# Splitting the last token chunk of the final expert into two column halves, across the down projection, the weighted sum and the output stores

A Trainium2 kernel in raw Bass, reviewed for correctness before it was run.

## The reference

~~~python
import numpy as np
import jax
import jax.numpy as jnp
def _softmax(x, axis=-1):
    return jax.nn.softmax(x, axis=axis)
def _gelu(x):
    return jax.nn.gelu(x, approximate=True)
def _silu(x):
    return jax.nn.silu(x)
def _sigmoid(x):
    return jax.nn.sigmoid(x)
def _layernorm(x, axis=-1, eps=1e-05):
    m = jnp.mean(x, axis=axis, keepdims=True)
    v = jnp.var(x, axis=axis, keepdims=True)
    return (x - m) / jnp.sqrt(v + eps)
def _scatter_add(tgt, idx, src, axis=0):
    return tgt.at[idx].add(src)
def _segment_sum(src, seg, n):
    return jax.ops.segment_sum(src, seg, n)
kernel_name = 'mk_decoder_preln_d1_seqx_r8_ec0aa5'
def setup_inputs(seed: int=0):
    np.random.seed(seed)
    _w = jnp.asarray
    def _rec_inputs():
        import jax
        import jax.numpy as jnp
        _rk = jax.random.key(seed)
        x = -0.000125 + 0.9999 * jax.random.normal(jax.random.fold_in(_rk, 1), (2, 256, 256), jnp.float32)
        _lenS = 256 - jax.random.randint(jax.random.fold_in(_rk, 7), (2,), 0, max(1, 256 // 4) + 1, jnp.int32)
        _lenS2 = 512 - jax.random.randint(jax.random.fold_in(_rk, 8), (2,), 0, max(1, 512 // 4) + 1, jnp.int32)
        _ctx_2048P = jax.random.normal(jax.random.fold_in(_rk, 11), (2, 16, 256), jnp.float32)
        _ctx_2048c = jax.random.dirichlet(jax.random.fold_in(_rk, 511), 0.3 * jnp.ones((16,), jnp.float32), (2, 512))
        _ctx_2048t = jnp.einsum('bsk,bkd->bsd', _ctx_2048c, _ctx_2048P)
        _ctx_2048t = _ctx_2048t * jax.lax.rsqrt(jnp.mean(jnp.square(_ctx_2048t)) + 1e-12) * 0.953939
        ctx_2048 = -0.000514642 + 1.00011 * (_ctx_2048t + 0.3 * jax.random.normal(jax.random.fold_in(_rk, 611), (2, 512, 256), jnp.float32))
        _validS = jnp.arange(256)[None, :] < _lenS[:, None]
        _validS2 = jnp.arange(512)[None, :] < _lenS2[:, None]
        _causal = jnp.tril(jnp.ones((256, 256), dtype=bool))
        mask_BxS2_bk0 = jnp.logical_not(jnp.broadcast_to(_validS2[:, :], (2, 512)))
        return (x, ctx_2048, mask_BxS2_bk0)
    x, ctx_2048, mask_BxS2_bk0 = _rec_inputs()
    def _L0_attn_setup():
        import jax, jax.numpy as jnp
        import numpy as np
        N_HEADS = 16
        key = jax.random.key(seed)
        ks = jax.random.split(key, 9)
        B, S, D = (2, 256, 256)
        s = 0.02
        return {'X': jax.random.normal(ks[0], (B, S, D), jnp.float32), 'Wq': jax.random.normal(ks[1], (D, D), jnp.float32) * s, 'bq': jax.random.normal(ks[2], (D,), jnp.float32) * s, 'Wk': jax.random.normal(ks[3], (D, D), jnp.float32) * s, 'bk': jax.random.normal(ks[4], (D,), jnp.float32) * s, 'Wv': jax.random.normal(ks[5], (D, D), jnp.float32) * s, 'bv': jax.random.normal(ks[6], (D,), jnp.float32) * s, 'Wo': jax.random.normal(ks[7], (D, D), jnp.float32) * s, 'bo': jax.random.normal(ks[8], (D,), jnp.float32) * s}
    _L0_attn_all = _L0_attn_setup()
    _L0_attn_in = {k: v for k, v in _L0_attn_all.items() if k in ('Wq', 'bq', 'Wk', 'bk', 'Wv', 'bv', 'Wo', 'bo')}
    del _L0_attn_all
    def _L0_xattn_setup():
        import jax, jax.numpy as jnp
        import numpy as np
        key = jax.random.key(seed)
        k1, k2, k3 = jax.random.split(key, 3)
        B, S, D, M = (8, 256, 256, 128)
        hidden_states = jax.random.normal(k1, (B, S, D), dtype=jnp.float32)
        memory_tokens = jax.random.normal(k2, (B, M, D), dtype=jnp.float32)
        memory_mask = jax.random.randint(k3, (B, M), 0, 2).astype(jnp.bool_)
        return {'hidden_states': hidden_states, 'memory_tokens': memory_tokens, 'memory_mask': memory_mask}
    _L0_xattn_all = _L0_xattn_setup()
    _L0_xattn_in = {k: v for k, v in _L0_xattn_all.items() if k in ()}
    del _L0_xattn_all
    def _L0_ffn_setup():
        import jax, jax.numpy as jnp
        import numpy as np
        ALPHA = 1.702
        LIMIT = 7.0
        TOP_K = 4
        B, S, H = (1, 128, 256)
        E, D = (16, 256)
        key = jax.random.key(seed)
        ks = jax.random.split(key, 7)
        s = 0.02
        return {'hidden_states': jax.random.normal(ks[0], (B, S, H), dtype=jnp.float32), 'router_weight': jax.random.normal(ks[1], (E, H), dtype=jnp.float32) * s, 'router_bias': jax.random.normal(ks[2], (E,), dtype=jnp.float32) * s, 'gate_up_proj': jax.random.normal(ks[3], (E, H, 2 * D), dtype=jnp.float32) * s, 'gate_up_proj_bias': jax.random.normal(ks[4], (E, 2 * D), dtype=jnp.float32) * s, 'down_proj': jax.random.normal(ks[5], (E, D, H), dtype=jnp.float32) * s, 'down_proj_bias': jax.random.normal(ks[6], (E, H), dtype=jnp.float32) * s}
    _L0_ffn_all = _L0_ffn_setup()
    _L0_ffn_in = {k: v for k, v in _L0_ffn_all.items() if k in ('router_weight', 'router_bias', 'gate_up_proj', 'gate_up_proj_bias', 'down_proj', 'down_proj_bias')}
    del _L0_ffn_all
    return {'x': x, 'ctx_2048': ctx_2048, 'mask_BxS2_bk0': mask_BxS2_bk0, 'L0_attn_Wq': _L0_attn_in['Wq'], 'L0_attn_bq': _L0_attn_in['bq'], 'L0_attn_Wk': _L0_attn_in['Wk'], 'L0_attn_bk': _L0_attn_in['bk'], 'L0_attn_Wv': _L0_attn_in['Wv'], 'L0_attn_bv': _L0_attn_in['bv'], 'L0_attn_Wo': _L0_attn_in['Wo'], 'L0_attn_bo': _L0_attn_in['bo'], 'L0_ffn_router_weight': _L0_ffn_in['router_weight'], 'L0_ffn_router_bias': _L0_ffn_in['router_bias'], 'L0_ffn_gate_up_proj': _L0_ffn_in['gate_up_proj'], 'L0_ffn_gate_up_proj_bias': _L0_ffn_in['gate_up_proj_bias'], 'L0_ffn_down_proj': _L0_ffn_in['down_proj'], 'L0_ffn_down_proj_bias': _L0_ffn_in['down_proj_bias']}
def reference(x, ctx_2048, mask_BxS2_bk0, L0_attn_Wq, L0_attn_bq, L0_attn_Wk, L0_attn_bk, L0_attn_Wv, L0_attn_bv, L0_attn_Wo, L0_attn_bo, L0_ffn_router_weight, L0_ffn_router_bias, L0_ffn_gate_up_proj, L0_ffn_gate_up_proj_bias, L0_ffn_down_proj, L0_ffn_down_proj_bias):
    import jax
    import jax.numpy as jnp
    def _L0_attn_ref(X, Wq, bq, Wk, bk, Wv, bv, Wo, bo):
        import jax, jax.numpy as jnp
        import numpy as np
        N_HEADS = 16
        B, S, D = X.shape
        H = N_HEADS
        d_head = D // H
        scale = jnp.asarray(1.0 / np.sqrt(np.sqrt(d_head)), X.dtype)
        Q = (X @ Wq.T + bq).reshape(B, S, H, d_head) * scale
        K = (X @ Wk.T + bk).reshape(B, S, H, d_head) * scale
        V = (X @ Wv.T + bv).reshape(B, S, H, d_head)
        scores = jnp.einsum('bqhd,bkhd->bhqk', Q, K)
        causal = jnp.tril(jnp.ones((S, S), bool))
        scores = jnp.where(causal[None, None], scores, -jnp.inf)
        attn = jax.nn.softmax(scores.astype(jnp.float32), axis=-1).astype(X.dtype)
        out = jnp.einsum('bhqk,bkhd->bqhd', attn, V).reshape(B, S, D)
        return out @ Wo.T + bo
    def _L0_xattn_ref(hidden_states, memory_tokens, memory_mask):
        import jax, jax.numpy as jnp
        import numpy as np
        B, S, D = hidden_states.shape
        scale = 1.0 / jnp.sqrt(jnp.asarray(D, hidden_states.dtype))
        scores = jnp.einsum('bsd,bmd->bsm', hidden_states, memory_tokens) * scale
        neg_inf = jnp.asarray(-1e+30, scores.dtype)
        scores = jnp.where(memory_mask[:, None, :], scores, neg_inf)
        attn = jax.nn.softmax(scores, axis=-1)
        readout = jnp.einsum('bsm,bmd->bsd', attn, memory_tokens)
        valid_b = jnp.any(memory_mask, axis=-1)
        out = jnp.where(valid_b[:, None, None], readout, jnp.zeros_like(readout))
        return out
    def _L0_ffn_ref(hidden_states, router_weight, router_bias, gate_up_proj, gate_up_proj_bias, down_proj, down_proj_bias):
        import jax, jax.numpy as jnp
        import numpy as np
        ALPHA = 1.702
        LIMIT = 7.0
        TOP_K = 4
        B, S, H = (1, 128, 256)
        E, D = (16, 256)
        batch, seq, hdim = hidden_states.shape
        x = hidden_states.reshape(-1, hdim)
        T = x.shape[0]
        logits = x @ router_weight.T + router_bias
        top_val, top_idx = jax.lax.top_k(logits, TOP_K)
        top_val = jax.nn.softmax(top_val, axis=-1)
        router_scores = jnp.zeros_like(logits).at[jnp.arange(T)[:, None], top_idx].set(top_val)
        gate_up = jnp.einsum('th,ehd->etd', x, gate_up_proj) + gate_up_proj_bias[:, None, :]
        gate = gate_up[..., ::2]
        up = gate_up[..., 1::2]
        gate = jnp.minimum(gate, LIMIT)
        up = jnp.clip(up, -LIMIT, LIMIT)
        glu = gate * jax.nn.sigmoid(gate * ALPHA)
        out = jnp.einsum('etd,edh->eth', (up + 1.0) * glu, down_proj) + down_proj_bias[:, None, :]
        out = out * router_scores.T[:, :, None]
        out = out.sum(axis=0)
        return out.reshape(batch, seq, hdim)
    x = x + _L0_attn_ref(_layernorm(x, axis=-1), L0_attn_Wq, L0_attn_bq, L0_attn_Wk, L0_attn_bk, L0_attn_Wv, L0_attn_bv, L0_attn_Wo, L0_attn_bo)
    x = x + _L0_xattn_ref(_layernorm(x, axis=-1), ctx_2048, mask_BxS2_bk0)
    x = x + _L0_ffn_ref(_layernorm(x, axis=-1), L0_ffn_router_weight, L0_ffn_router_bias, L0_ffn_gate_up_proj, L0_ffn_gate_up_proj_bias, L0_ffn_down_proj, L0_ffn_down_proj_bias)
    return x
_drawn_inputs = setup_inputs
def setup_inputs(seed=0):
    import zlib
    import numpy as np
    out = dict(_drawn_inputs(seed))
    spreads = {}
    factors = {'L0_attn_Wq': 8.0,
     'L0_attn_bq': 8.0,
     'L0_attn_Wk': 8.0,
     'L0_attn_bk': 64.0,
     'L0_attn_Wv': 3.89,
     'L0_attn_bv': 8.0,
     'L0_attn_Wo': 3.657,
     'L0_attn_bo': 3.177,
     'L0_ffn_router_bias': 8.0,
     'L0_ffn_gate_up_proj_bias': 43.906,
     'L0_ffn_down_proj_bias': 6.436,
     'L0_ffn_gate_up_proj': 3.075,
     'L0_ffn_down_proj': 2.695}
    for name, (base, spread) in spreads.items():
        noise = np.random.default_rng([zlib.crc32(name.encode()), seed]).standard_normal(out[name].shape)
        drawn = base * np.exp(spread * noise) if base else spread * noise
        out[name] = jnp.asarray(drawn.astype(out[name].dtype))
    for name, factor in factors.items():
        out[name] = (out[name] * factor).astype(out[name].dtype)
    return out
~~~

## The kernel before

This version passed the check below.

Parts that the change does not touch are left out, as marked.

~~~python
import math
from contextlib import ExitStack
import concourse.bass as bass
from concourse import mybir
F32 = mybir.dt.float32
F32R = mybir.dt.float32r
BF16 = mybir.dt.bfloat16
U8 = mybir.dt.uint8
ALU = mybir.AluOpType
ACT = mybir.ActivationFunctionType
AX = mybir.AxisListType
P = 128
B, S, D = 2, 256, 256
M = 512
H, DH = 16, 16
E, F = 16, 256
TOP_K = 4
T = B * S
NC = T // P
QC = S // P
KD = D // P
KM = M // P
HG = 4
NG = H // HG
G8 = P // DH
BLK = 3
HP = 32
EPS = 1e-5
ALPHA, LIMIT = 1.702, 7.0
GLU_MAX = LIMIT / (1.0 + math.exp(-ALPHA * LIMIT))
NEG = -1e30
HUGE = 3e38
GU = 2 * F * KD
DW = D * KD
ROWS3 = 2 * 32 + E
def decoder_layer(nc, x_d, ctx_d, ctxT_d, wqkv_d, wo_d, params_d, rows_d, mask_d, dbias_d, we_d, out_d):
    ctx = ExitStack()
    with ctx:
        def sb(name, shape, dt=F32):
            return ctx.enter_context(nc.sbuf_tensor(name, shape, dt))
        def sem(name):
            return ctx.enter_context(nc.semaphore(name))
        PS = ctx.enter_context(nc.psum_tensor("PS", [P, 8, 512], F32))
        first_use = ExitStack()
        x = first_use.enter_context(nc.sbuf_tensor("x", [P, NC, D], F32))
        ctxT = first_use.enter_context(nc.sbuf_tensor("ctxT", [P, B * KD, M], F32))
        wqkv = first_use.enter_context(nc.sbuf_tensor("wqkv", [P, 3, KD, D], F32))
# ... lines 48 to 121 left out
        erec = sb("erec", [P, NC])
        score = sb("score", [P, NC, E])
        score3 = sb("score3", [P, NC, ROWS3])
        scoreT = sb("scoreT", [ROWS3, T], F32R)
        XH = sb("XH", [P, KD, T], F32R)
        XL = sb("XL", [P, KD, T], F32R)
# ... lines 128 to 131 left out
        HH = [sb(f"HH{i}", [P, KD, T], F32R) for i in range(2)]
        HL = [sb(f"HL{i}", [P, KD, T], F32R) for i in range(2)]
# ... lines 134 to 141 left out
        cth, ctl = [keys_high0[:, :, :], keys_high1[:, :, :]], [keys_low[:, b * KD:(b + 1) * KD, :] for b in range(B)]
        glu, upc, hid = (pt_flat[:, i * KD * T:(i + 1) * KD * T].rearrange("p (m t) -> p m t", m=KD) for i in range(3))
        acc = x3
        qkv_in = [sem(f"w{n}_in") for n in "qkv"]
        x_in = [sem(f"x_in{c}") for c in range(NC)]
# ... lines 147 to 166 left out
        router_high, router_low = sem("router_high"), sem("router_low")
        cth_done, ctl_done = sem("cth_done"), sem("ctl_done")
        yh_done, yl_done = sem("yh_done"), sem("yl_done")
        xs_done, xbias_done, xexp_done, xpT_done = sem("xs_done"), sem("xbias_done"), sem("xexp_done"), sem("xpT_done")
        xpt_done, xav_done, x3_done = sem("xpt_done"), sem("xav_done"), sem("x3_done")
        xh_done, xl_done = sem("xh_done"), sem("xl_done")
        kh_done, kl_done, qh_done, ql_done = (sem(n) for n in ("kh_done", "kl_done", "qh_done", "ql_done"))
        logit_ps, dlog_done, elog_done, score_done = sem("logit_ps"), sem("dlog_done"), sem("elog_done"), sem("score_done")
        scoreT_ps, scoreT_done, dbias_ps = sem("scoreT_ps"), sem("scoreT_done"), sem("dbias_ps")
        whg_done, wlg_done, whd_done, wld_done = sem("whg_done"), sem("wlg_done"), sem("whd_done"), sem("wld_done")
        gu_done, glu_done, up_done, upc_done = (sem(n) for n in ("gu_done", "glu_done", "up_done", "upc_done"))
        hid_done, hh_done, hl_done, y_done, acc_done = (
            sem(n) for n in ("hid_done", "hh_done", "hl_done", "y_done", "acc_done"))
        out_done = sem("out_done")
        dbias_zero, dbias_split, score3_zero, score_parts = (sem(n) for n in ("dbias_zero", "dbias_split", "score3_zero", "score_parts"))
        XS_BANK, XT_BANK, XV_BANK = (7, 2, 4, 5), (3, 4, 6, 3), (1, 2, 4, 5)
        NV = 2 * B * NG
        Q_BANK = (2, 7)
        TAIL = 2 * NG + 3
        block = ctx.enter_context(nc.Block())
        def wait(eng, s, value):
            if not isinstance(value, int) or value > 0:
                eng.wait_ge(s, value)
        LAST = E - 1
        LAST_BANK = (6, 6, 7, 0)
        PARTS = [(b, m) for b in range(B) for m in range(KD)]
        def all_experts(eng, body, last):
            for e in (0, 1):
                body(e, e, 0)
            with eng.Fori(1, E // 2 - 1) as pair:
                for slot in (0, 1):
                    body(pair * 2 + slot, slot, pair)
            body(LAST - 1, 0, LAST // 2)
            last()
        xv = x_d.rearrange("b (c p) d -> p (b c) d", p=P)
        ov = out_d.rearrange("b (c p) d -> p (b c) d", p=P)
        @block.sync
        def _(sp):
            for c in (0, 2):
                sp.dma_start(x[:, c, :], xv[:, c, :]).then_inc(x_in[c], 16)
            for j in (1, 0, 2):
                sp.dma_start(wqkv[:, j], wqkv_d[:, j]).then_inc(qkv_in[j], 16)
            sp.dma_start(rows[:, :], rows_d.rearrange("(a n) -> a n", a=1).to_broadcast([P, 2 * D + E])).then_inc(row_in, 16)
            for e in range(2):
                sp.dma_start(raw_g[e][:, :], we_d[e, :, 0:GU]).then_inc(raw_g_in[e], 16)
                sp.dma_start(raw_w[e][:, :], we_d[e, :, GU:]).then_inc(raw_w_in[e], 16)
            sp.dma_start(wo[:, :, :], wo_d).then_inc(wo_in, 16)
            sp.dma_start(mask8[:, :], mask_d.rearrange("(a n) -> a n", a=1).to_broadcast([P, B * M])).then_inc(mask_in, 16)
            sp.dma_start(ctxT[:, :, :], ctxT_d).then_inc(ctxT_in, 16)
            sp.dma_start(ctx_sb[:, :, :], ctx_d.rearrange("b (c p) d -> p (b c) d", p=P)).then_inc(ctx_in, 16)
            sp.wait_ge(dbias_zero, 1)
            for block in range(3):
                sp.dma_start(dbias[block * 32:block * 32 + E, :], dbias_d).then_inc(dbias_in, 16)
            with sp.Fori(1, E // 2) as pair:
                for slot in (0, 1):
                    sp.wait_ge(wlg_done, pair * 2 + slot - 1)
                    expert = we_d[bass.ts(pair * 2 + slot, 1)].rearrange("e p n -> p (e n)")
                    sp.dma_start(raw_g[slot][:, :], expert[:, 0:GU]).then_inc(raw_g_in[slot], 16)
                    sp.wait_ge(wld_done, pair * 2 + slot - 1)
                    sp.dma_start(raw_w[slot][:, :], expert[:, GU:]).then_inc(raw_w_in[slot], 16)
            for c in range(NC):
                sp.wait_ge(acc_done, NC * E + c + 1)
                sp.dma_start(ov[:, c, :], acc[:, c, :]).then_inc(out_done, 16)
            sp.wait_ge(out_done, 16 * NC)
        @block.gpsimd
        def _(pool):
            step = [0]
            def link(ins):
                step[0] += 1
                ins.then_inc(const_step, 1)
                pool.wait_ge(const_step, step[0])
            g = nc.gpsimd
            g.memset(warm[:, :], 0.0).then_inc(warm_done, 1)
            g.memset(half[:, :], -0.5)
            g.memset(eps[:, :], EPS).then_inc(eps_done, 1)
            link(g.memset(ident[:, :], 0.0))
            g.affine_select(out=ident[:, :], in_=ident[:, :], compare_op=ALU.not_equal, fill=1.0, base=0,
                            pattern=[[-1, P]], channel_multiplier=1).then_inc(ident_done, 1)
            link(g.memset(headmask[:, :], -DH ** -0.25))
            link(g.affine_select(out=headmask[:, :], in_=headmask[:, :], compare_op=ALU.is_ge, fill=0.0, base=0,
                                 pattern=[[-DH, G8]], channel_multiplier=1))
            g.affine_select(out=headmask[:, :], in_=headmask[:, :], compare_op=ALU.is_ge, fill=0.0, base=DH - 1,
                            pattern=[[DH, G8]], channel_multiplier=-1).then_inc(mask_done, 1)
            link(g.memset(causal[:, :], 0.0))
            for cols in (slice(0, P), slice(2 * P, BLK * P)):
                g.affine_select(out=causal[:, cols], in_=causal[:, cols], compare_op=ALU.is_ge, fill=-NEG, base=0,
                                pattern=[[-1, P]], channel_multiplier=1).then_inc(causal_done, 1)
            g.memset(ones_f[:, :], 1.0)
# ... lines 255 to 259 left out
            def rstds(n):
                chunks = slice((n - 1) % B * QC, (n - 1) % B * QC + QC)
                pool.wait_ge(stat_done, n + 2)
                g.tensor_tensor(rstd[:, chunks], ve[:, chunks], half[:, chunks], ALU.pow).then_inc(rstd_done, 1)
            def add_output_bias():
                pool.wait_ge(row_in, 16)
                for c in range(NC):
                    pool.wait_ge(x_in[c], 16)
                    i = g.tensor_tensor(xb[:, c, :], x[:, c, :], bo_b, ALU.add)
                i.then_inc(xb_done, 1)
            def low_projection(j):
# ... lines 271 to 284 left out
            def low_down(e, slot):
                wait(pool, whd_done, e + 1)
                wait(pool, y_done, (e - 1) * 2)
                g.tensor_tensor(WLd[slot][:, :, :].rearrange("p k d -> p (k d)"), raw_w[slot][:, :],
                                WHd[slot][:, :, :].rearrange("p k d -> p (k d)").bitcast(F32), ALU.subtract
# ... lines 290 to 293 left out
            def masks():
# ... lines 295 to 301 left out
                for b in range(B):
                    g.tensor_scalar(pen[:, b * M:(b + 1) * M], pen[:, b * M:(b + 1) * M], valid[:, b:b + 1], -NEG,
                                    ALU.subtract, ALU.mult).then_inc(pen_done, 1)
            def split_router():
                pool.wait_ge(param_in, 16)
# ... lines 307 to 339 left out
            pool.wait_ge(dbias_split, 1)
            g.tensor_scalar(dbias_high[:, :], dbias_high[:, :].bitcast(F32), low_rows[:, 0:1], None, ALU.mult).then_inc(dbias_split, 1)
            pool.wait_ge(dbias_split, 2)
            g.tensor_tensor(dbias3[:, :], dbias[:, :], dbias_high[:, :].bitcast(F32), ALU.add).then_inc(dbias_split, 1)
            rstds(2)
            rstds(3)
# ... lines 346 to 355 left out
        def _(act):
# ... lines 357 to 386 left out
            def high_down(e, slot, pair):
                act.wait_ge(raw_w_in[slot], pair * 16 + 16)
                wait(act, y_done, (e - 1) * 2)
                a.activation(WHd[slot][:, :, :].rearrange("p k d -> p (k d)"), raw_w[slot][:, :], ACT.Copy
                             ).then_inc(whd_done, 1)
# ... lines 392 to 427 left out
            for v in range(NV + 2):
                if v == 2:
                    high_queries(1)
                if v == NV - 1:
                    high_tokens(7, 4, slice(0, S), yh_done)
                if v < NV:
                    exps(v)
# ... lines 435 to 453 left out
                if v == TAIL:
                    act.wait_ge(lnT_done, 3)
                    a.activation(attT[:, :, 0:S], turned(7, slice(0, S)), ACT.Copy).then_inc(attT_done[0], 1)
                if v == NV:
                    context_exp(0)
# ... lines 459 to 466 left out
            context_take(1)
            high_tokens(7, 7, slice(S, S + P), yh_done)
            high_tokens(3, 8, slice(S + P, T), yh_done)
            context_exp(2)
            context_exp(3)
            act.wait_ge(xs_done, 2)
            context_take(2)
            context_take(3)
            high_tokens(0, 9, slice(0, S), xh_done)
            a.preload_act_table_set("gelu_apprx_sigmoid_and_others")
            act.wait_ge(xs_done, NC)
            high_tokens(6, 10, slice(S, S + P), xh_done)
            high_tokens(4, 11, slice(S + P, T), xh_done)
            act.wait_ge(dlog_done, 1)
            a.activation(elog[:, :, :], dlog[:, :, :], ACT.Tanh, scale=0.125).then_inc(elog_done, 1)
            def expert(e, slot, pair):
# ... lines 483 to 490 left out
                def high(m):
                    act.wait_ge(hid_done, e * 2 + (m + 1))
                    wait(act, y_done, (e - 1) * 2)
                    a.activation(HH[slot][:, m, :], hid[:, m, :], ACT.Copy).then_inc(hh_done, 1)
                take(0)
                take(1)
                high(0)
                high(1)
                if isinstance(e, int) and e == 0:
                    act.wait_ge(scoreT_ps, 1)
                    a.activation(scoreT[:, :], PS[0:ROWS3, 6, :], ACT.Copy).then_inc(scoreT_done, 1)
                if not isinstance(e, int) or e + 2 < E:
                    high_gate_up(e + 2, slot, pair + 1)
                if not isinstance(e, int) or e + 1 < LAST:
                    high_down(e + 1, 1 - slot, pair + slot)
            def last():
                def take(b, m):
                    half_ = slice(b * S, (b + 1) * S)
                    act.wait_ge(gu_done, LAST * 4 + 2 * m + 1)
                    act.wait_ge(hid_done, LAST * KD)
                    a.activation(glu[:, m, half_], PS[:, 2 * m, half_], ACT.Gelu_apprx_sigmoid, bias=gub[:, LAST, 0, m:m + 1]
                                 ).then_inc(glu_done, 1)
                    act.wait_ge(gu_done, LAST * 4 + 2 * m + 2)
                    a.activation(upc[:, m, half_], PS[:, 2 * m + 1, half_], ACT.Identity, bias=bup1[:, LAST, m:m + 1]
                                 ).then_inc(up_done, 1)
                for b in range(B):
                    for m in range(KD):
                        take(b, m)
            all_experts(act, expert, last)
        @block.vector
        def _(dve):
            v_ = nc.vector
            step = [0]
            def link(ins):
                step[0] += 1
                ins.then_inc(dve_step, 1)
                dve.wait_ge(dve_step, step[0])
            def row_stats(src, c):
                v_.bn_stats(stats[:, c, :], src[:, c, :]).then_inc(bn_done, 1)
            def variances(n, chunks):
                dve.wait_ge(bn_done, NC + n * QC)
                for c in chunks:
                    i = v_.bn_aggr(mv[:, c, :], stats[:, c, :])
                link(i)
                cs = slice(chunks[0], chunks[-1] + 1)
                v_.tensor_scalar(ve[:, cs], mv[:, cs, 1], EPS, None, ALU.add).then_inc(stat_done, 1)
            def normalise(src, n, chunks):
                dve.wait_ge(rstd_done, n + 1)
                for c in chunks:
                    v_.tensor_scalar(xn[:, c, :], src[:, c, :], mv[:, c, 0:1], rstd[:, c:c + 1], ALU.subtract, ALU.mult
                                     ).then_inc(xn_done, 1)
            for b in range(B):
                for c in range(b * QC, (b + 1) * QC):
# ... lines 544 to 557 left out
            def take_keys(m):
                dve.wait_ge(k_ps, m + 1)
                v_.tensor_scalar(kT[:, m, :], PS[:, 4 + m, :], bk[:, m:m + 1], DH ** -0.25, ALU.add, ALU.mult
                                 ).then_inc(k_done, 1)
            def take_queries(m):
                dve.wait_ge(q_ps, m + 1)
                for r in range(2):
                    v_.tensor_scalar(qpar[:, m, r, :], PS[:, Q_BANK[m], :], bq[:, m:m + 1], parity[:, r:r + 1], ALU.add, ALU.mult
                                     ).then_inc(q_done, 1)
            def low_queries(m):
                dve.wait_ge(qh_done, m + 1)
                v_.tensor_tensor(ql[m], q2[m], qh[m].bitcast(F32), ALU.subtract).then_inc(ql_done, 1)
            dve.wait_ge(mask_done, 1)
            v_.tensor_reduce(parity[:, :], headmask[:, :].rearrange("p (i r) -> p r i", r=2), AX.X, ALU.add).then_inc(parity_done, 1)
            dve.wait_ge(parity_done, 1)
            dve.wait_ge(param_in, 16)
# ... lines 574 to 577 left out
            def take_values(b):
                for c in range(b * QC, (b + 1) * QC):
                    dve.wait_ge(v_ps, c // 2 * 2 + 2)
                    v_.tensor_tensor(vp[:, c, :, 0:DH], PS[:, 6 + c // 2, (c % 2) * D:(c % 2 + 1) * D].rearrange("p (h d) -> p h d", d=DH),
                                     bv_b.rearrange("p (h d) -> p h d", d=DH), ALU.add).then_inc(v_done, 1)
            def outputs(b, qc, bank):
                dve.wait_ge(back_done, b * QC + qc + 1)
                heads = PS[:, bank, :].rearrange("p (h i) -> p h i", i=HP)
                link(v_.reciprocal(rsum[:, qc, :], heads[:, :, DH]))
                v_.tensor_tensor(att[:, b * QC + qc, :].rearrange("p (h i) -> p h i", i=DH), heads[:, :, 0:DH],
                                 rsum[:, qc, :].unsqueeze(2).to_broadcast([P, H, DH]), ALU.mult).then_inc(att_done, 1)
            def residual(b, j, place):
                dve.wait_ge(proj_done, b * QC + j + 1)
                link(v_.tensor_tensor(x2[:, b * QC + j, :], place, xb[:, b * QC + j, :], ALU.add))
                row_stats(x2, b * QC + j)
            def centre(b):
                cs = slice(b * QC, (b + 1) * QC)
                dve.wait_ge(bn_done, NC + (b + 1) * QC)
                for c in range(b * QC, (b + 1) * QC):
                    i = v_.bn_aggr(mv[:, c, :], stats[:, c, :])
                link(i)
                v_.tensor_scalar(ve[:, cs], mv[:, cs, 1], EPS, None, ALU.add).then_inc(stat_done, 1)
                for c in range(b * QC, (b + 1) * QC):
                    v_.tensor_scalar(xn[:, c, :], x2[:, c, :], mv[:, c, 0:1], None, ALU.subtract).then_inc(xn_done, 1)
            def context_scale(b):
                cs = slice(b * QC, (b + 1) * QC)
                dve.wait_ge(rstd_done, b + 3)
                link(v_.tensor_scalar(xscale[:, cs], rstd[:, cs], D ** -0.5, None, ALU.mult))
            def context_max(c):
                dve.wait_ge(xs_done, c + 1)
                if c >= 2:
                    dve.wait_ge(xpT_done, c - 1)
                link(v_.tensor_tensor_reduce(out=xp[c % 2], in0=PS[:, XS_BANK[c], :], in1=pen[:, c // QC * M:(c // QC + 1) * M],
                                             scale=1.0, scalar=-HUGE, op0=ALU.add, op1=ALU.max, accum_out=xmax[:, c:c + 1]))
                v_.tensor_scalar(xbias[:, c:c + 1], xmax[:, c:c + 1], -1.0, xscale[:, c:c + 1], ALU.mult, ALU.mult
                                 ).then_inc(xbias_done, 1)
            def context_weight(c):
                dve.wait_ge(xexp_done, c + 1)
                link(v_.reciprocal(xrec[:, c:c + 1], xsum[:, c:c + 1]))
                link(v_.tensor_tensor(xrv[:, c:c + 1], xrec[:, c:c + 1], valid[:, c // QC:c // QC + 1], ALU.mult))
            def context_out(c):
                dve.wait_ge(xav_done, c + 1)
                v_.scalar_tensor_tensor(out=x3[:, c, :], in0=PS[:, XV_BANK[c], 0:D], scalar=xrv[:, c:c + 1],
                                        in1=x2[:, c, :], op0=ALU.mult, op1=ALU.add).then_inc(x3_done, 1)
            def context_stats(c):
                dve.wait_ge(x3_done, c + 1)
# ... lines 624 to 701 left out
            context_weight(3)
            low_tokens(0, xh_done, 1, slice(0, S), xl_done)
            context_out(2)
            context_stats(2)
# ... lines 706 to 708 left out
            normalise(x3, 5, (2, 3))
            low_tokens(6, xh_done, 2, slice(S, S + P), xl_done)
            low_tokens(4, xh_done, 3, slice(S + P, T), xl_done)
            dve.wait_ge(logit_ps, 3)
            logit_parts = PS[:, 7, 0:NC * 2 * E].rearrange("p (c h e) -> p c h e", h=2, e=E)
            link(v_.tensor_tensor(logits[:, :, :], logit_parts[:, :, 1, :], rb_b.unsqueeze(1).to_broadcast([P, NC, E]), ALU.add))
            link(v_.tensor_tensor(logits[:, :, :], logit_parts[:, :, 0, :], logits[:, :, :], ALU.add))
            for c in range(NC):
                i = v_.max(top8[:, c, :], logits[:, c, :])
# ... lines 718 to 722 left out
            link(v_.tensor_tensor(eq[:, :, :], logits[:, :, :], kth, ALU.is_equal))
            link(v_.tensor_reduce(cnt[:, :], gt[:, :, :], AX.X, ALU.add))
            v_.tensor_scalar(need[:, :], cnt[:, :], -1.0, float(TOP_K), ALU.mult, ALU.add)
            for c in range(NC):
                i = v_.tensor_tensor_scan(rank[:, c, :], ones_f[:, :], eq[:, c, :], 0.0, ALU.mult, ALU.add)
            link(i)
            dve.wait_ge(elog_done, 1)
            v_.tensor_scalar(root[:, :, :], elog[:, :, :], -1.0, 1.0, ALU.mult, ALU.add)
            link(v_.tensor_tensor(within[:, :, :], rank[:, :, :], need[:, :].unsqueeze(2).to_broadcast([P, NC, E]), ALU.is_le))
            v_.reciprocal(esel[:, :, :], root[:, :, :])
            link(v_.tensor_tensor(sel_eq[:, :, :], eq[:, :, :], within[:, :, :], ALU.mult))
            v_.scalar_tensor_tensor(out=root[:, :, :], in0=elog[:, :, :], scalar=1.0, in1=esel[:, :, :], op0=ALU.add, op1=ALU.mult)
            link(v_.tensor_tensor(sel[:, :, :], sel_eq[:, :, :], gt[:, :, :], ALU.add))
            link(v_.tensor_tensor(esel[:, :, :], root[:, :, :], root[:, :, :], ALU.mult))
            link(v_.tensor_tensor(elog[:, :, :], esel[:, :, :], esel[:, :, :], ALU.mult))
            link(v_.tensor_tensor(esel[:, :, :], elog[:, :, :], sel[:, :, :], ALU.mult))
            link(v_.tensor_reduce(etot[:, :], esel[:, :, :], AX.X, ALU.add))
            link(v_.reciprocal(erec[:, :], etot[:, :]))
            link(v_.tensor_tensor(score[:, :, :], esel[:, :, :], erec[:, :].unsqueeze(2).to_broadcast([P, NC, E]), ALU.mult))
            dve.wait_ge(score3_zero, 1)
            high, low_, again = (score3[:, :, n * 32:n * 32 + E] for n in range(3))
            link(v_.tensor_copy(high.bitcast(F32R), score[:, :, :]))
            v_.tensor_tensor(low_, score[:, :, :], high, ALU.subtract)
            v_.tensor_copy(again, high).then_inc(score_done, 1)
            def weighted_sum(e, slot, chunks):
                for c in chunks:
                    if c % 2 == 0:
                        dve.wait_ge(y_done, e * 2 + (c // 2 + 1))
                    dve.wait_ge(acc_done, e * NC + (c + 1))
                    v_.scalar_tensor_tensor(out=acc[:, c, :], in0=PS[:, 4 + 2 * slot + c // 2, (c % 2) * D:(c % 2 + 1) * D],
                                            scalar=score[:, c, bass.ds(e, 1)], in1=acc[:, c, :], op0=ALU.mult, op1=ALU.add
                                            ).then_inc(acc_done, 1)
            def expert(e, slot, pair):
                def product(m):
# ... lines 757 to 760 left out
                    wait(dve, hl_done, e * 2 + (m - 1))
                    v_.scalar_tensor_tensor(out=hid[:, m, :], in0=glu[:, m, :], scalar=GLU_MAX, in1=upc[:, m, :],
                                            op0=ALU.min, op1=ALU.mult).then_inc(hid_done, 1)
                def low(m):
                    dve.wait_ge(hh_done, e * 2 + (m + 1))
                    v_.tensor_tensor(HL[slot][:, m, :], hid[:, m, :], HH[slot][:, m, :].bitcast(F32), ALU.subtract
                                     ).then_inc(hl_done, 1)
                product(0)
                product(1)
                low(0)
                if isinstance(e, int) and e == 0:
                    low(1)
                    for c in range(NC):
                        dve.wait_ge(dbias_ps, c // 2 * 2 + 2)
                        v_.tensor_tensor(acc[:, c, :], PS[:, 6 + c // 2, (c % 2) * D:(c % 2 + 1) * D], x3[:, c, :], ALU.add
                                         ).then_inc(acc_done, 1)
                else:
                    low(1)
                    weighted_sum(e - 1, 1 - slot, range(NC))
            def last():
                first = LAST * KD + 1
                def product(b, m):
                    half_, n = slice(b * S, (b + 1) * S), b * KD + m
                    dve.wait_ge(up_done, first + n)
                    v_.tensor_scalar(upc[:, m, half_], upc[:, m, half_], 1.0 - LIMIT, 1.0 + LIMIT, ALU.max, ALU.min
                                     ).then_inc(upc_done, 1)
                    dve.wait_ge(glu_done, first + n)
                    dve.wait_ge(upc_done, first + n)
                    dve.wait_ge(hl_done, LAST * KD)
                    v_.scalar_tensor_tensor(out=hid[:, m, half_], in0=glu[:, m, half_], scalar=GLU_MAX, in1=upc[:, m, half_],
                                            op0=ALU.min, op1=ALU.mult).then_inc(hid_done, 1)
                for b in range(B):
                    for m in range(KD):
                        product(b, m)
                weighted_sum(LAST - 1, 0, range(NC))
                for c in range(NC):
                    dve.wait_ge(y_done, LAST * 2 + max(c, 1))
                    dve.wait_ge(acc_done, LAST * NC + c + 1)
                    v_.scalar_tensor_tensor(out=acc[:, c, :], in0=PS[:, LAST_BANK[c], (c % 2) * D:(c % 2 + 1) * D],
                                            scalar=score[:, c, LAST:E], in1=acc[:, c, :], op0=ALU.mult, op1=ALU.add
                                            ).then_inc(acc_done, 1)
            all_experts(dve, expert, last)
        @block.tensor
        def _(pe):
            t = nc.tensor
            def transposes(src, b, bank, ready, count):
                for j in range(QC):
                    pe.wait_ge(ready, count - QC + j + 1)
                    for k in range(KD):
                        i = t.transpose(PS[:, bank, (k * 2 + j) * P:(k * 2 + j + 1) * P],
                                        src[:, b * QC + j, k * P:(k + 1) * P], ident[:, :])
                i.then_inc(lnT_done, 1)
            def turn_chunk(src, c, bank):
                for k in range(KD):
                    i = t.transpose(PS[:, bank, k * P:(k + 1) * P], src[:, c, k * P:(k + 1) * P], ident[:, :])
                i.then_inc(lnT_done, 1)
            pe.wait_ge(warm_done, 1)
            def keep_warm(bank, n):
                for _ in range(n):
                    t.matmul(PS[:, bank, :], warm[:, 0:P], warm[:, :], start=True, stop=True)
            keep_warm(7, 10)
            pe.wait_ge(ident_done, 1)
            for b in range(B):
                transposes(xn, b, b, xn_done, (b + 1) * QC)
            def project_heads(j, m, bank, done):
                cols = slice(m * P, (m + 1) * P)
                pe.wait_ge(wqkv_high_done[j], 1)
                for k in range(KD):
                    t.matmul(PS[:, bank, :], wqkv_high[:, j, k, cols], XH[:, k, :], start=(k == 0), stop=False)
                for k in range(KD):
                    t.matmul(PS[:, bank, :], wqkv_high[:, j, k, cols], XL[:, k, :], start=False, stop=False)
                pe.wait_ge(wqkv_low_done[j], 1)
                for k in range(KD):
                    i = t.matmul(PS[:, bank, :], wqkv_low[:, j, k, cols], XH[:, k, :], start=False, stop=(k == KD - 1))
                i.then_inc(done, 1)
            def first_heads(j, m, bank, done):
                cols = slice(m * P, (m + 1) * P)
                pe.wait_ge(wqkv_high_done[j], 1)
                for b in range(B):
                    tokens = slice(b * S, (b + 1) * S)
                    pe.wait_ge(tH_done, b + 1)
                    for k in range(KD):
                        t.matmul(PS[:, bank, tokens], wqkv_high[:, j, k, cols], XH[:, k, tokens], start=(k == 0), stop=False)
                    pe.wait_ge(wqkv_low_done[j], 1)
                    for k in range(KD):
                        t.matmul(PS[:, bank, tokens], wqkv_low[:, j, k, cols], XH[:, k, tokens], start=False, stop=False)
                    pe.wait_ge(tL_done, b + 1)
                    for k in range(KD):
                        i = t.matmul(PS[:, bank, tokens], wqkv_high[:, j, k, cols], XL[:, k, tokens], start=False, stop=(k == KD - 1))
                i.then_inc(done, 1)
            first_heads(1, 0, 4, k_ps)
# ... lines 852 to 864 left out
            def scores(v):
# ... lines 866 to 876 left out
                outs = [PS[:, 2 * (v % 3) + j, :] for j in range(2)]
                tiles = [slice(HP * (2 * pair + j), HP * (2 * pair + j + 1)) for j in range(2)]
                for out, tile in zip(outs, tiles):
                    t.matmul(out[:, 0:P], qpar[tile, g, r, b * S:b * S + P], kT[tile, g, b * S:b * S + P],
# ... lines 881 to 1050 left out
            def down(e, slot):
                pe.wait_ge(hl_done, e * 2 + 2)
                pe.wait_ge(wld_done, e + 1)
                wait(pe, acc_done, e * NC)
                for c in range(NC):
                    n = 0
                    for k in range(KD):
                        for hh, w in ((HH, WHd), (HL, WHd), (HH, WLd)):
                            i = t.matmul(PS[:, 4 + 2 * slot + c // 2, (c % 2) * D:(c % 2 + 1) * D], hh[slot][:, k, c * P:(c + 1) * P],
                                         w[slot][:, k, :], start=(n == 0), stop=(n == 3 * KD - 1))
                            n += 1
                    if c % 2 == 1:
                        i.then_inc(y_done, 1)
            def weighted_biases():
                pe.wait_ge(scoreT_done, 1)
                pe.wait_ge(dbias_split, 3)
                for c in range(NC):
                    t.matmul(PS[:, 6 + c // 2, (c % 2) * D:(c % 2 + 1) * D], scoreT[:, c * P:(c + 1) * P], dbias3[:, :], start=True, stop=True
                             ).then_inc(dbias_ps, 1)
            def both(e, slot, pair):
                if not isinstance(e, int) or e + 1 < E:
                    gate_up(e + 1, 1 - slot)
                if isinstance(e, int) and e == 0:
                    weighted_biases()
                down(e, slot)
            def last():
                pe.wait_ge(raw_w_in[1], 16 * E // 2)
                weights = raw_w[1][:, :].rearrange("p (k d) -> p k d", k=KD)
                for c in range(NC):
                    if c % QC == 0:
                        pe.wait_ge(hid_done, LAST * KD + (c // QC + 1) * KD)
                        pe.wait_ge(acc_done, LAST * NC - NC + QC + c)
                    for k in range(KD):
                        i = t.matmul(PS[:, LAST_BANK[c], (c % 2) * D:(c % 2 + 1) * D], hid[:, k, c * P:(c + 1) * P],
                                     weights[:, k, :], start=(k == 0), stop=(k == KD - 1))
                    if c >= 1:
                        i.then_inc(y_done, 1)
            all_experts(pe, both, last)
def kernel(**inputs):
    import numpy as np
    import concourse.bacc as bacc
    from concourse.bass_utils import run_bass_kernel_spmd
    a = {n: np.ascontiguousarray(v) for n, v in inputs.items()}
    def rows_in(w):
        return w.reshape(-1, P, w.shape[-1]).transpose(1, 0, 2)
    heads = np.arange(H).reshape(KD, HG, 2).transpose(0, 2, 1).reshape(-1)
    order = (heads[:, None] * DH + np.arange(DH)).reshape(-1)
    wqkv = np.stack([rows_in(w.T) for w in (a["L0_attn_Wq"], a["L0_attn_Wk"], a["L0_attn_Wv"][order])], axis=1)
    wo = rows_in(a["L0_attn_Wo"].T[order])
    gub = a["L0_ffn_gate_up_proj_bias"].reshape(E, KD, P, 2).transpose(2, 0, 3, 1)
    params = np.concatenate([a["L0_attn_bq"].reshape(KD, P).T, a["L0_attn_bk"].reshape(KD, P).T, gub.reshape(P, -1),
                             rows_in(a["L0_ffn_router_weight"].T).reshape(P, -1)], axis=1)
    rows = np.concatenate([a["L0_attn_bv"][order], a["L0_attn_bo"], a["L0_ffn_router_bias"]])
    gup = a["L0_ffn_gate_up_proj"].reshape(E, KD, P, F, 2).transpose(0, 2, 1, 4, 3).reshape(E, P, GU)
    down = a["L0_ffn_down_proj"].reshape(E, KD, P, D).transpose(0, 2, 1, 3).reshape(E, P, DW)
    ctxT = a["ctx_2048"].transpose(2, 0, 1).reshape(KD, P, B, M).transpose(1, 2, 0, 3).reshape(P, B * KD, M)
    arrays = {
        "x_d": a["x"], "ctx_d": a["ctx_2048"], "ctxT_d": ctxT, "wqkv_d": wqkv, "wo_d": wo, "params_d": params,
        "rows_d": rows, "mask_d": a["mask_BxS2_bk0"].reshape(-1), "dbias_d": a["L0_ffn_down_proj_bias"],
        "we_d": np.concatenate([gup, down], axis=2),
    }
    arrays = {n: np.ascontiguousarray(v) for n, v in arrays.items()}
    nc = bacc.Bacc("TRN2", target_bir_lowering=False, num_devices=1)
    args = [nc.dram_tensor(n, v.shape, mybir.dt.from_np(v.dtype), kind="ExternalInput").ap() for n, v in arrays.items()]
    out = nc.dram_tensor("out_d", (B, S, D), F32, kind="ExternalOutput").ap()
# ... lines 1116 to 1119 left out
~~~

## The change

The tail of the kernel is a serial chain of down projection, weighted sum and store for the last token chunk. The change cuts that chunk into two 128-column halves in separate PSUM banks, so that VectorE can accumulate the first half while TensorE computes the second. SP stores the first half and the ACT queue stores the second, which shortens the exposed tail.

~~~diff
--- before.py
+++ after.py
@@ -187,9 +187,11 @@
         def wait(eng, s, value):
             if not isinstance(value, int) or value > 0:
                 eng.wait_ge(s, value)
         LAST = E - 1
-        LAST_BANK = (6, 6, 7, 0)
+        LAST_BANK = (6, 6, 7, 0, 1)
+        HALF = D // 2
+        last_cols = [slice(j * HALF, (j + 1) * HALF) for j in range(2)]
         PARTS = [(b, m) for b in range(B) for m in range(KD)]
         def all_experts(eng, body, last):
             for e in (0, 1):
                 body(e, e, 0)
@@ -223,12 +225,14 @@
                     expert = we_d[bass.ts(pair * 2 + slot, 1)].rearrange("e p n -> p (e n)")
                     sp.dma_start(raw_g[slot][:, :], expert[:, 0:GU]).then_inc(raw_g_in[slot], 16)
                     sp.wait_ge(wld_done, pair * 2 + slot - 1)
                     sp.dma_start(raw_w[slot][:, :], expert[:, GU:]).then_inc(raw_w_in[slot], 16)
-            for c in range(NC):
+            for c in range(NC - 1):
                 sp.wait_ge(acc_done, NC * E + c + 1)
                 sp.dma_start(ov[:, c, :], acc[:, c, :]).then_inc(out_done, 16)
-            sp.wait_ge(out_done, 16 * NC)
+            sp.wait_ge(acc_done, NC * E + NC)
+            sp.dma_start(ov[:, NC - 1, last_cols[0]], acc[:, NC - 1, last_cols[0]]).then_inc(out_done, 16)
+            sp.wait_ge(out_done, 16 * (NC + 1))
         @block.gpsimd
         def _(pool):
             step = [0]
             def link(ins):
@@ -515,8 +519,10 @@
                                  ).then_inc(up_done, 1)
                 for b in range(B):
                     for m in range(KD):
                         take(b, m)
+                act.wait_ge(acc_done, NC * E + NC + 1)
+                act.dma_start(ov[:, NC - 1, last_cols[1]], acc[:, NC - 1, last_cols[1]]).then_inc(out_done, 16)
             all_experts(act, expert, last)
         @block.vector
         def _(dve):
             v_ = nc.vector
@@ -792,13 +798,18 @@
                 for b in range(B):
                     for m in range(KD):
                         product(b, m)
                 weighted_sum(LAST - 1, 0, range(NC))
-                for c in range(NC):
+                for c in range(NC - 1):
                     dve.wait_ge(y_done, LAST * 2 + max(c, 1))
                     dve.wait_ge(acc_done, LAST * NC + c + 1)
                     v_.scalar_tensor_tensor(out=acc[:, c, :], in0=PS[:, LAST_BANK[c], (c % 2) * D:(c % 2 + 1) * D],
                                             scalar=score[:, c, LAST:E], in1=acc[:, c, :], op0=ALU.mult, op1=ALU.add
+                                            ).then_inc(acc_done, 1)
+                for j, cols in enumerate(last_cols):
+                    dve.wait_ge(y_done, LAST * 2 + NC - 1 + j)
+                    v_.scalar_tensor_tensor(out=acc[:, NC - 1, cols], in0=PS[:, LAST_BANK[NC - 1 + j], cols],
+                                            scalar=score[:, NC - 1, LAST:E], in1=acc[:, NC - 1, cols], op0=ALU.mult, op1=ALU.add
                                             ).then_inc(acc_done, 1)
             all_experts(dve, expert, last)
         @block.tensor
         def _(pe):
@@ -1075,17 +1086,22 @@
                 down(e, slot)
             def last():
                 pe.wait_ge(raw_w_in[1], 16 * E // 2)
                 weights = raw_w[1][:, :].rearrange("p (k d) -> p k d", k=KD)
-                for c in range(NC):
+                for c in range(NC - 1):
                     if c % QC == 0:
                         pe.wait_ge(hid_done, LAST * KD + (c // QC + 1) * KD)
                         pe.wait_ge(acc_done, LAST * NC - NC + QC + c)
                     for k in range(KD):
                         i = t.matmul(PS[:, LAST_BANK[c], (c % 2) * D:(c % 2 + 1) * D], hid[:, k, c * P:(c + 1) * P],
                                      weights[:, k, :], start=(k == 0), stop=(k == KD - 1))
                     if c >= 1:
                         i.then_inc(y_done, 1)
+                for j, cols in enumerate(last_cols):
+                    for k in range(KD):
+                        i = t.matmul(PS[:, LAST_BANK[NC - 1 + j], cols], hid[:, k, (NC - 1) * P:NC * P], weights[:, k, cols],
+                                     start=(k == 0), stop=(k == KD - 1))
+                    i.then_inc(y_done, 1)
             all_experts(pe, both, last)
 def kernel(**inputs):
     import numpy as np
     import concourse.bacc as bacc
~~~

## The check

The check is the build for the chip, then a run in the instruction-level simulator with its race detector on. The run must end, and the outputs must be finite and agree with the reference within bounds. The ways it can end:

A. it passes
B. a data race: two accesses to the same memory (SBUF, PSUM or DRAM) that nothing orders, a PSUM bank conflict among them
C. a semaphore race: a wait that different increments can meet, or an increment or clear that is not ordered with a wait and can change what the wait sees
D. deadlock or hang: instructions wait on each other for ever, whether the build finds the cycle, the simulator stops, or the run times out
E. NaN or inf turns up in an output or on the way
F. wrong values: finite, but they differ from the reference by more than the check allows
G. a read of memory that was never written or still holds another tile's data, or an access out of bounds
H. the build refuses the kernel: no space, an operand or instruction that the hardware rules do not allow, or a check of the builder such as low-precision accumulation
I. the chip stops the program with an error

## The review, before the run

**PSUM banks 0 and 1.** The halves go to `PS[:, LAST_BANK[NC - 1 + j], cols]`, which is bank 0 columns 0:128 and bank 1 columns 128:256. Both banks held the last expert's gate and up results for m=0, read by ACT in `take(b, 0)`. At c=2 PE waits for `hid_done` of 30+4=34. Each product behind that count waited on `glu_done` and `up_done`, so all ACT reads of banks 0 to 3 are finished. Safe.

**Bank conflicts and accumulation flags.** VectorE reads bank 0 for j=0 while PE writes bank 1 for j=1. During chunks 0 to 2 it reads banks 6 and 7, and `weighted_sum(LAST - 1, 0, ...)` reads banks 4 and 5. No bank is shared at the same time. Each half has its own start/stop group, one per bank, so no `start` clears an open group. Safe.

**`y_done`.** Experts 0 to 14 give 30. Chunk 1 makes 31, chunk 2 makes 32, and the halves make 33 and 34. VectorE waits for 31, 31, 32, then `LAST * 2 + NC - 1 + j`, which is 33 and 34. Exact.

**`acc_done` for the stores.** The bias add gives 4, and weighted sums 0 to 13 bring it to 60. `weighted_sum(14)` reaches 64, chunks 0 to 2 reach 67, and the halves reach 68 and 69. SP waits for 65, 66, 67, 68 and ACT for 69. Each store follows its own write, and the two halves are disjoint in SBUF and DRAM.

**`out_done`.** Five DMAs of 16 give 80, and SP waits for `16 * (NC + 1)`, also 80. Only all five increments can meet that wait, although two queues contribute. No cycle appears: ACT's wait is its last work, and VectorE needs nothing from ACT after the takes.

**`acc` on VectorE itself.** This place deserves the least trust. The old loop waited `dve.wait_ge(acc_done, LAST * NC + c + 1)` for every chunk, so chunk 3 waited for 64. That count is the completion of `weighted_sum(14)` on `acc[:, 3, :]`.

The new loop runs `range(NC - 1)` and stops at 63. The half loop has only `dve.wait_ge(y_done, LAST * 2 + NC - 1 + j)`. It reads and rewrites `acc[:, NC - 1, cols]`, last written by the fourth instruction of `weighted_sum(14)`.

No other edge supplies the missing count. The 63 wait covers chunk 2 of that sum, which was issued before chunk 3. The `y_done` value of 33 comes from a PE stream whose last `acc_done` wait was 60. The remaining link is VectorE program order, with three instructions between.

The Trainium skill's VectorE page says that the pipeline drain does not make a same-engine read-after-write safe. It also says one intervening operation removed the stale read on silicon, so values would probably be right. A detector that follows semaphore edges sees an unordered write and read.

The passing version treats same-engine hazards as needing semaphores. `link` wraps dependent VectorE steps, and `upc_done` and `parity_done` are waited on by the engine that raises them. Product even waits on `hl_done` before rewriting `hid`. No unguarded dependency of this kind appears in the visible VectorE code.

**Shapes and numerics.** `weights[:, k, cols]` and `hid[:, k, 3*P:4*P]` give a [128, 128] result, and k accumulates in the same order as before. The scalar `score[:, NC - 1, LAST:E]` is [P, 1]. The operand dtypes are unchanged. Store runs are 512 bytes. Every output column is written.

**Chances.** A 0.20, B 0.72, C 0.02, D 0.01, E 0.01, F 0.02, G 0.01, H 0.01, I 0.00.

Forecast: B

## The result

The version failed with a data race.

~~~text
RaceCondition: Single-core race (core 0)
READ(x3) without proper synchronization with prior op WRITE(x3) which is DVE instruction #437, but this READ is only synchronized with DVE instructions through #436.
Prior Instruction I-1411 : DVE TensorScalarPtr wait:S[acc_done]>=60 out=[dt.float32@x3_set+768:[[1024, 128], [1, 256]]] in=[dt.float32@PS_set+2816:[[4096, 128], [1, 256]], dt.float32@score_set+62:[[64, 128], [1, 1]], dt.float32@x3_set+768:[[1024, 128], [1, 256]]] op0=AluOpType.mult reverse0=False op1=AluOpType.add reverse1=False apply_transpose=False is_tensor_scalar_addr=False is_scalar_tensor_tensor=True is_tensor_tensor_scan=False negate_second_output=False  update:S[acc_done]++1
Current Instruction I-1422 : DVE TensorScalarPtr wait:S[y_done]>=33 out=[dt.float32@x3_set+768:[[1024, 128], [1, 128]]] in=[dt.float32@PS_set:[[4096, 128], [1, 128]], dt.float32@score_set+63:[[64, 128], [1, 1]], dt.float32@x3_set+768:[[1024, 128], [1, 128]]] op0=AluOpType.mult reverse0=False op1=AluOpType.add reverse1=False apply_transpose=False is_tensor_scalar_addr=False is_scalar_tensor_tensor=True is_tensor_tensor_scan=False negate_second_output=False  update:S[acc_done]++1
~~~

## The repair

A later version passed the same check. Against the failing version:

~~~diff
--- before.py
+++ after.py
@@ -801,18 +801,19 @@
                 weighted_sum(LAST - 1, 0, range(NC))
                 for c in range(NC - 1):
                     dve.wait_ge(y_done, LAST * 2 + max(c, 1))
                     dve.wait_ge(acc_done, LAST * NC + c + 1)
                     v_.scalar_tensor_tensor(out=acc[:, c, :], in0=PS[:, LAST_BANK[c], (c % 2) * D:(c % 2 + 1) * D],
                                             scalar=score[:, c, LAST:E], in1=acc[:, c, :], op0=ALU.mult, op1=ALU.add
                                             ).then_inc(acc_done, 1)
                 for j, cols in enumerate(last_cols):
                     dve.wait_ge(y_done, LAST * 2 + NC - 1 + j)
+                    dve.wait_ge(acc_done, LAST * NC + NC)
                     v_.scalar_tensor_tensor(out=acc[:, NC - 1, cols], in0=PS[:, LAST_BANK[NC - 1 + j], cols],
                                             scalar=score[:, NC - 1, LAST:E], in1=acc[:, NC - 1, cols], op0=ALU.mult, op1=ALU.add
                                             ).then_inc(acc_done, 1)
             all_experts(dve, expert, last)
         @block.tensor
         def _(pe):
             t = nc.tensor
             def transposes(src, b, bank, ready, count):
                 for j in range(QC):
~~~

## Why

The fault is a wait that was lost when the loop was split. Before the change, the VectorE loop `for c in range(NC):` held `dve.wait_ge(acc_done, LAST * NC + c + 1)`. With `LAST` 15 and `NC` 4 it waited for 61, 62, 63 and 64. The change shortens the loop to `range(NC - 1)`, so it stops at 63. Chunk 3 moves to `for j, cols in enumerate(last_cols):`, whose only wait is `dve.wait_ge(y_done, LAST * 2 + NC - 1 + j)`.

The meaning of 64 follows from the increments of `acc_done`. The bias addition raises it to 4, and the weighted sums of experts 0 to 13 add 56, giving 60. `weighted_sum(LAST - 1, 0, range(NC))` then raises it to 61, 62, 63 and 64 with chunks 0 to 3. So 64 is the completion of expert 14's update of `acc[:, 3, :]`.

Both instructions in the message can be identified by their operands. I-1411 waits for `acc_done` 60, reads `PS_set+2816` (bank 5, column 256) and reads `score_set+62` (chunk 3, expert 14). That is the last trip of `weighted_sum(14)`. I-1422 reads `PS_set` from offset 0 with 128 columns and `score_set+63` (chunk 3, expert 15), and waits for `y_done` 33. That is the trip j=0 of the new loop. Both touch `x3_set+768`, which is chunk 3 of `acc`, because the code sets `acc = x3`.

The words `only synchronized with DVE instructions through #436` fit the count. The wait for 63 covers chunk 2 of expert 14, one instruction before #437. Nothing later adds to that. `y_done` 33 is raised by TensorE, whose own last wait on `acc_done` is `LAST * NC - NC + QC + c` at c=2, which is 60. Program order on VectorE alone does not satisfy the detector.

The repair adds one line inside the half loop: `dve.wait_ge(acc_done, LAST * NC + NC)`, the lost value 64. This is a cure. The count cannot reach 64 before I-1411 completes, since VectorE makes all the increments, the ones before it stop at 63, and the later ones come from instructions behind I-1411 in VectorE's strict FIFO queue. It cannot hang, because its increments come from earlier instructions. In the trip j=1 it adds nothing new, since the same engine has already seen 64. One such wait placed before the loop would be enough (not run).

The repair leaves everything else alone: the fifth `LAST_BANK` entry, the two TensorE groups, the `y_done` counts, the two half stores and the `out_done` total of 80. The repaired version passed with these unchanged, so none of them causes the failure.

The run stopped at j=0. By the code, j=1 had the same gap on columns 128:256, with only `y_done` 34 in front of it, but no run shows that on its own.

## On a chip

Probably only the checker objects: the Trainium skill's VectorE page measured stale same-engine reads between consecutive operations and says that one intervening operation removed them, and the code puts three between the write and the read. The same page says that the pipeline drain does not make such a read safe, so the order rested on distance and not on a wait, and no chip run is shown.

## The review in hindsight

The review was right in both cause and letter. The deciding step was writing out the old loop's waits and noticing that the new one "stops at 63", while 64 is the completion of `weighted_sum(14)` on `acc[:, 3, :]`.

It then closed the other paths by number: the 63 wait reaches only chunk 2, and `y_done` 33 comes from TensorE, which last waited for 60. The message confirms this with "only synchronized with DVE instructions through #436". The review also separated the detector's view from the silicon's, which kept the measured effect of an intervening operation from turning into a forecast that the version passes.

## What to carry to other kernels

When one trip is peeled off a loop or split in two, list every wait the old trip made and find each value again in the new code. A VectorE instruction that accumulates in place, as here, needs two orders: one for the operand another engine produces, and one for its own engine's previous write of the accumulator. A wait on the other engine supplies the second only if that engine's increment is itself ordered after that write, directly or through further waits, and the race detector did not accept VectorE program order in its place.
